# A change to a kernel

A Trainium2 kernel in Tile. Each change is traced through the code before it is run; then its result is given, and at the end why.

## The reference

~~~python
import numpy as np
import jax
import jax.numpy as jnp
def _softmax(x, axis=-1):
    return jax.nn.softmax(x, axis=axis)
def _gelu(x):
    return jax.nn.gelu(x, approximate=True)
def _silu(x):
    return jax.nn.silu(x)
def _sigmoid(x):
    return jax.nn.sigmoid(x)
def _layernorm(x, axis=-1, eps=1e-05):
    m = jnp.mean(x, axis=axis, keepdims=True)
    v = jnp.var(x, axis=axis, keepdims=True)
    return (x - m) / jnp.sqrt(v + eps)
def _scatter_add(tgt, idx, src, axis=0):
    return tgt.at[idx].add(src)
def _segment_sum(src, seg, n):
    return jax.ops.segment_sum(src, seg, n)
kernel_name = 'mk_flamingo_gated_d1_seqx_r2_639a69'
def setup_inputs(seed: int=0):
    np.random.seed(seed)
    _w = jnp.asarray
    def _rec_inputs():
        import jax
        import jax.numpy as jnp
        _rk = jax.random.key(seed)
        x = -0.000125 + 0.9999 * jax.random.normal(jax.random.fold_in(_rk, 1), (2, 1024, 2048), jnp.float32)
        _lenS = 1024 - jax.random.randint(jax.random.fold_in(_rk, 7), (2,), 0, max(1, 1024 // 4) + 1, jnp.int32)
        _lenS2 = 2048 - jax.random.randint(jax.random.fold_in(_rk, 8), (2,), 0, max(1, 2048 // 4) + 1, jnp.int32)
        _ctx_4096P = jax.random.normal(jax.random.fold_in(_rk, 11), (2, 16, 2048), jnp.float32)
        _ctx_4096c = jax.random.dirichlet(jax.random.fold_in(_rk, 511), 0.3 * jnp.ones((16,), jnp.float32), (2, 2048))
        _ctx_4096t = jnp.einsum('bsk,bkd->bsd', _ctx_4096c, _ctx_4096P)
        _ctx_4096t = _ctx_4096t * jax.lax.rsqrt(jnp.mean(jnp.square(_ctx_4096t)) + 1e-12) * 0.953939
        ctx_4096 = -5.72187e-05 + 0.999849 * (_ctx_4096t + 0.3 * jax.random.normal(jax.random.fold_in(_rk, 611), (2, 2048, 2048), jnp.float32))
        _g = jax.random.normal(jax.random.fold_in(_rk, 9001), (2, 1), jnp.float32)
        _g = jnp.sign(_g) * jnp.maximum(jnp.abs(_g), 1.0) + (_g == 0) * 1.0
        g_xattn = _g[0]
        g_ffn = _g[1]
        return (x, ctx_4096, g_xattn, g_ffn)
    x, ctx_4096, g_xattn, g_ffn = _rec_inputs()
    def _L0_xattn_setup():
        import jax, jax.numpy as jnp
        import numpy as np
        QMIN = 0.0
        QMAX = 255.0
        def fake_quant(x, scale, zp):
            s = scale.reshape(())
            z = zp.reshape(())
            q = jnp.clip(jnp.round(x / s + z), QMIN, QMAX)
            return (q - z) * s
        key = jax.random.key(seed)
        k1, k2 = jax.random.split(key)
        B, M, K, N = (4, 1024, 2048, 2048)
        x1 = jax.random.normal(k1, (B, M, K), dtype=jnp.float32)
        x2 = jax.random.normal(k2, (B, K, N), dtype=jnp.float32)
        x1_scale = jnp.full((1,), 8.0 / 255.0, dtype=jnp.float32)
        x1_zp = jnp.full((1,), 128.0, dtype=jnp.float32)
        x2_scale = jnp.full((1,), 8.0 / 255.0, dtype=jnp.float32)
        x2_zp = jnp.full((1,), 128.0, dtype=jnp.float32)
        return {'x1': x1, 'x2': x2, 'x1_scale': x1_scale, 'x1_zp': x1_zp, 'x2_scale': x2_scale, 'x2_zp': x2_zp}
    _L0_xattn_all = _L0_xattn_setup()
    _L0_xattn_in = {k: v for k, v in _L0_xattn_all.items() if k in ('x1_scale', 'x1_zp', 'x2_scale', 'x2_zp')}
    del _L0_xattn_all
    def _L0_ffn_setup():
        import jax, jax.numpy as jnp
        import numpy as np
        EPS = 1e-05
        QN, QP = (-128.0, 127.0)
        key = jax.random.key(seed)
        kx, kw = jax.random.split(key)
        x = jax.random.normal(kx, (4, 1024, 2048), dtype=jnp.float32)
        weight = jax.random.normal(kw, (2048, 2048), dtype=jnp.float32)
        return {'x': x, 'weight': weight}
    _L0_ffn_all = _L0_ffn_setup()
    _L0_ffn_in = {k: v for k, v in _L0_ffn_all.items() if k in ('weight',)}
    del _L0_ffn_all
    return {'x': x, 'ctx_4096': ctx_4096, 'g_xattn': g_xattn, 'g_ffn': g_ffn, 'L0_xattn_x1_scale': _L0_xattn_in['x1_scale'], 'L0_xattn_x1_zp': _L0_xattn_in['x1_zp'], 'L0_xattn_x2_scale': _L0_xattn_in['x2_scale'], 'L0_xattn_x2_zp': _L0_xattn_in['x2_zp'], 'L0_ffn_weight': _L0_ffn_in['weight']}
def reference(x, ctx_4096, g_xattn, g_ffn, L0_xattn_x1_scale, L0_xattn_x1_zp, L0_xattn_x2_scale, L0_xattn_x2_zp, L0_ffn_weight):
    import jax
    import jax.numpy as jnp
    def _L0_xattn_ref(x1, x2, x1_scale, x1_zp, x2_scale, x2_zp):
        import jax, jax.numpy as jnp
        import numpy as np
        QMIN = 0.0
        QMAX = 255.0
        def fake_quant(x, scale, zp):
            s = scale.reshape(())
            z = zp.reshape(())
            q = jnp.clip(jnp.round(x / s + z), QMIN, QMAX)
            return (q - z) * s
        q1 = fake_quant(x1, x1_scale, x1_zp)
        q2 = fake_quant(x2, x2_scale, x2_zp)
        return jnp.matmul(q1, q2)
    def _L0_ffn_ref(x, weight):
        import jax, jax.numpy as jnp
        import numpy as np
        EPS = 1e-05
        QN, QP = (-128.0, 127.0)
        s = QP / jnp.clip(jnp.max(jnp.abs(x), axis=-1, keepdims=True), 1e-05, None)
        q = jnp.clip(jnp.round(x * s), QN, QP)
        xq = q / s
        scale_w = 1.0 / jnp.clip(jnp.mean(jnp.abs(weight)), EPS, None)
        tw = jnp.clip(jnp.round(weight * scale_w), -1.0, 1.0)
        out = jnp.einsum('bsi,oi->bso', xq, tw) / scale_w
        return out
    x = x + jnp.tanh(g_xattn[0]) * _L0_xattn_ref(_layernorm(x, axis=-1), ctx_4096, L0_xattn_x1_scale, L0_xattn_x1_zp, L0_xattn_x2_scale, L0_xattn_x2_zp)
    x = x + jnp.tanh(g_ffn[0]) * _L0_ffn_ref(_layernorm(x, axis=-1), L0_ffn_weight)
    return x
_drawn_inputs = setup_inputs
def setup_inputs(seed=0):
    import zlib
    import numpy as np
    out = dict(_drawn_inputs(seed))
    spreads = {}
    factors = {}
    for name, (base, spread) in spreads.items():
        noise = np.random.default_rng([zlib.crc32(name.encode()), seed]).standard_normal(out[name].shape)
        drawn = base * np.exp(spread * noise) if base else spread * noise
        out[name] = jnp.asarray(drawn.astype(out[name].dtype))
    for name, factor in factors.items():
        out[name] = (out[name] * factor).astype(out[name].dtype)
    return out
~~~

## The kernel

This version passes the check below. Parts that the changes do not touch are left out, as marked.

~~~python
from contextlib import ExitStack
import concourse.bass as bass
import concourse.tile as tile
from concourse import mybir
from concourse.bass import ts
from concourse.masks import make_identity
from concourse._compat import with_exitstack
F32 = mybir.dt.float32
F16 = mybir.dt.float16
I16 = mybir.dt.int16
F8 = mybir.dt.float8e4
AF = mybir.ActivationFunctionType
ALU = mybir.AluOpType
AX = mybir.AxisListType
LN_EPS = 1e-5
Q_EPS = 1e-5
CENTER = 128.0
# ... lines 18 to 24 stand in the diff
    def step(
        self, engine, weight, due, do, rd=(), wr=(), take=None, give=(), dma=0.0, hold=0.0, port=False
    ):
        n = len(self.steps)
        after = set()
        for key in rd:
            if key in self.writer:
                after.add(self.writer[key])
        for key in wr:
            after.update(self.readers.pop(key, ()))
            if key in self.writer:
                after.add(self.writer[key])
            self.writer[key] = n
        for key in rd:
            self.readers.setdefault(key, []).append(n)
        after.discard(n)
        self.steps.append((engine, weight, due, do, after, take, tuple(give), dma, hold, port))
        return n
    def order(self, due, follow, waits, slots=None):
# ... lines 44 to 48 left out
        for n, s in enumerate(steps):
            free.setdefault(s[0], 0.0)
            open_.setdefault(s[0], [])
            if not waits[n]:
                open_[s[0]].append(n)
        slot, took, order, ends, passed = {}, {}, [], [0.0] * len(steps), []
        inf = float("inf")
        for _ in steps:
            best = None
            for engine, cand in open_.items():
                first, pick = inf, None
                for n in cand:
                    at = max(free[engine], early[n])
                    take = steps[n][5]
# ... lines 63 to 66 left out
                    if at < first - 1e-6 or (at < inf and at <= first + 1e-6 and (due[n], n) < pick):
                        first, pick = min(at, first), (due[n], n)
# ... lines 69 to 72 left out
            _, weight, _, _, _, take, give, dma, _, port = steps[n]
# ... lines 74 to 99 left out
    def latest(self, ends, passed, follow):
        steps = self.steps
        last = max(ends)
        start, back = [last] * len(steps), {s[0]: last for s in steps}
        limit = [last - (s[7] + self.LANDING if s[7] else 0.0) for s in steps]
        ahead = [list(s[4]) for s in steps]
# ... lines 106 to 134 left out
        due, best = [s[2] for s in steps], None
# ... lines 136 to 140 left out
        for n, slot in best[1]:
# ... lines 142 to 159 left out
):
    nc = tc.nc
    P = 128
    B, M, K = x.shape
    N = ctx_in.shape[2]
    O, I = weight.shape
    assert ctx_in.shape[1] == K and N == K and I == N and O == N
    MT, KT, OT = M // P, K // P, O // P
    H = 1024
    U = 512
    NQ = N // U
    PB = I // (2 * P)
    HB = KT // 2
    NTP, NWORK = 5, 4
    ctx.enter_context(tc.manual_schedule())
    const = ctx.enter_context(tc.tile_pool(name="const", bufs=1))
    psum = ctx.enter_context(tc.tile_pool(name="psum", bufs=1, space=bass.MemoryType.PSUM))
    mm = [psum.tile([P, 2 * U], F32, name=f"mm{i}") for i in range(3)]
    tr = [psum.tile([P, U], F32, name=f"tr{i}") for i in range(2)]
# ... lines 179 to 195 left out
    rs1 = scal[:, 0:1]
# ... lines 197 to 199 left out
    zc1 = scal[:, 2:3]
# ... lines 201 to 218 left out
    acc = const.tile([P, MT], F32, name="acc")
    rowg = const.tile([P, 2 * MT], F32, name="rowg")
    am = const.tile([P, 2 * MT], F32, name="am")
    ca = const.tile([P, 2 * KT * H], F16, name="ca")
    tw = const.tile([P, NQ * PB * U], I16, name="tw")
    HOME = (3, 2, 0, 1)
    resid = const.tile([P, MT, K], F32, name="resid")
    turned = const.tile([P, NTP, K], F16, name="turned")
    work = const.tile([P, NWORK, K], F16, name="work")
# ... lines 228 to 231 left out
    def in_ca(slot):
        return ca.bitcast(F32)[:, slot * 2 * H : (slot + 1) * 2 * H]
    def in_tw(slot):
        return tw.bitcast(F32)[:, slot * 2 * H : (slot + 1) * 2 * H]
    def tw_pairs(q):
        s = HOME[q]
        return tw[:, s * PB * U : (s + 1) * PB * U].rearrange("p (k o) -> p k o", k=PB)
    def tw_rows(q):
        s = HOME[q]
        w8 = tw.bitcast(F8)[:, s * 2 * PB * U : (s + 1) * 2 * PB * U]
        return w8.rearrange("p (k o j) -> p k j o", k=PB, j=2)
    def ca_keys(slot):
        return [("ca", 2 * slot), ("ca", 2 * slot + 1)]
    def tw_keys(slot):
        return [("tw", 2 * slot), ("tw", 2 * slot + 1)]
    def place_of(s):
        return (in_ca(s), ca_keys(s)) if s >= 0 else (in_tw(-1 - s), tw_keys(-1 - s))
    xrow = x.rearrange("b (t p) k -> (b t) p k", p=P)
    orow = out.rearrange("b (t p) k -> (b t) p k", p=P)
    plan = Plan({"work": NWORK, "tp": NTP, "mm": 3, "tr": 2})
    step = plan.step
    aT, qT, pm = {}, {}, {}
    taken = {}
    def res(t):
        return resid[:, t % MT, :]
    def xk(t, h=None):
        return [("x", t % MT, i) for i in ((0, 1) if h is None else (h,))]
    strip = const.tile([P, 30 * 2 * MT], F32, name="strip")
    stats6 = const.tile([P, 4, K // 512, nc.vector.BN_STATS_DIM], F32, name="stats6")
    used = [0]
    def tiny(n=1):
        used[0] += n
        return strip[:, used[0] - n : used[0]]
    def load_x(t, due, queue, halves=1, hold=0.0):
        w = K // halves
        for h in range(halves):
            def bring(h=h):
                q = nc.sync if queue == "SP" else nc.gpsimd
# ... lines 270 to 303 stand in the diff
                s["q"] = work[:, slot, :]
            nc.scalar.activation(
# ... lines 306 to 313 stand in the diff
                s["q"][:, ts(i, n)], s["q"].bitcast(I16)[:, ts(i, n)], -128.0, 127.0, ALU.max, ALU.min
            )
        def turn(h, slot):
            s["pt", h] = tr[slot].bitcast(F16).rearrange("p (c r) -> p c r", c=HB)
            for c in range(HB):
                nc.tensor.transpose(s["pt", h][:, c, :], s["q"][:, ts(h * HB + c, P)], ident)
        def copy(h, slot=None):
            if h == 0:
                d = turned[:, slot, :] if place is None else place[0]
                aT[t] = d.rearrange("p (k r) -> p k r", k=KT)
            (nc.scalar.copy if h == 0 else nc.vector.tensor_copy)(aT[t][:, ts(h, HB), :], s["pt", h])
        def turn_dma(slot):
            aT[t] = turned[:, slot, :].rearrange("p (k r) -> p k r", k=KT)
            nc.sync.dma_start_transpose(aT[t], s["q"])
        def fold(i):
            p, q = part(t), s["q"]
            if i == 0:
                nc.gpsimd.tensor_add(p, q[:, 0:U], q[:, U : 2 * U])
            elif i < 3:
                nc.gpsimd.tensor_add(p, p, q[:, ts(i + 1, U)])
            else:
                nc.gpsimd.tensor_add(p[:, 0:256], p[:, 0:256], p[:, 256:512])
                nc.gpsimd.tensor_add(p[:, 0:P], p[:, 0:P], p[:, P : 2 * P])
        def rowsum():
            p = part(t)[:, 0:P]
            nc.scalar.activation(p, p, AF.Identity, scale=g1d2, accum_out=rowg[:, t : t + 1])
# ... lines 340 to 355 stand in the diff
        q_keys = [key("q", i) for i in range(pieces)]
        if by_pe:
            by = [None, None]
# ... lines 359 to 365 stand in the diff
                    "ACT" if h == 0 else "DVE", 1.0 if h == 0 else 0.7, due - 20,
                    (lambda h: lambda slot=None: copy(h, slot))(h),
                    rd=[key("pt", h)] + ([("aT", t, 0)] if h else []),
                    wr=[("aT", t, h)] + (place[1] if place and h == 0 else []),
                    take=take, give=[by[h]],
                )
                if take:
                    taken["aT", t] = c
        else:
            taken["aT", t] = step(
                "SP", 1.3, due, turn_dma, rd=q_keys, wr=[("aT", t, 0), ("aT", t, 1)], take="tp",
                dma=2.85, port=None,
            )
# ... lines 379 to 385 stand in the diff
        else:
            step("ACT", 2.1, due + 8, rowsum_act, wr=q_keys + [("rowg", t)], give=[work_by])
    def part(t):
        o = 5 * PB * U // 2 + H + (t % 2) * U
        return tw.bitcast(F16)[:, o : o + U]
# ... lines 391 to 393 left out
    def context(b, h, kt, n, place, due, queue, add_due, hold=0.0):
        s = {}
        a = a2(kt, h * H, n * H)
        unit = ("ca", h * HB + kt // 2)
        key = ("c", b, h, kt)
        def bring(slot=None):
            s["w"] = place[0] if place else work[:, slot, :].bitcast(F32)
            src = ctx_in[b, kt * P : (kt + n) * P, ts(h, H)].rearrange("(k p) c -> p k c", p=P)
            q = nc.sync if queue == "SP" else nc.gpsimd
            q.dma_start(out=s["w"].rearrange("p (k c) -> p k c", k=n), in_=src)
        def quant():
            nc.scalar.activation(a.bitcast(I16), s["w"], AF.Identity, bias=zc2, scale=rs2)
        def clip():
            nc.vector.tensor_scalar(a, a.bitcast(I16), -128.0, 127.0, ALU.max, ALU.min)
        def add():
            r = colg.bitcast(F16)[:, ts(h, 2 * H)]
            if kt < 4:
                nc.vector.tensor_add(r, a2(0, h * H, 2 * H), a2(2, h * H, 2 * H))
            else:
                nc.vector.tensor_add(r, r, a2(kt - kt % 2, h * H, 2 * H))
        land = place[1] if place else [key]
        by = step(
            queue, 0.5, due, bring, wr=land, take=None if place else "work", dma=1.28 * n, hold=hold
        )
        step(
            "ACT", 0.4 + 0.85 * n, due, quant, rd=land, wr=[unit], give=[] if place else [by]
        )
        step("DVE", 0.1 + 0.3 * n, due, clip, wr=[unit], port=True)
# ... lines 422 to 426 left out
    def column_term(h, due):
# ... lines 428 to 437 left out
        by = [
# ... lines 439 to 444 left out
        for q in range(2):
            step(
                "ACT", 0.75, due, lambda q=q: term(q), rd=[("pc", h, 0), ("pc", h, 1)],
                wr=[("colg", h)], give=[by[q]],
            )
    def first(t, h, due):
        v = res(t)[:, ts(h, H)]
        def mult(kts, slot=None):
            if slot is not None:
                pm[t] = mm[slot]
            for kt in kts:
                for q in range(2):
                    nc.tensor.matmul(
                        pm[t][:, ts(q, U)],
                        aT[t][:, kt, :],
                        a2(kt, h * H + q * U, U),
# ... lines 461 to 463 left out
        def add():
            nc.vector.scalar_tensor_tensor(v, pm[t], g1, v, ALU.mult, ALU.add)
        by = None
        for p in range(HB):
            last = p == HB - 1 and h == 1 and ("aT", t) in taken
            n = step(
                "PE", 0.87, due, (lambda p: lambda slot=None: mult((2 * p, 2 * p + 1), slot))(p),
                rd=[("aT", t, 2 * p // HB), ("ca", h * HB + p)] + aT_keys.get(t, []),
                wr=[("pm", t)], take=None if p else "mm", give=[taken["aT", t]] if last else [],
            )
            by = n if p == 0 else by
        step("DVE", 1.36, due - 30.0, add, rd=[("pm", t)], wr=xk(t, h), give=[by])
    aT_keys = {}
    def terms(t, due):
        v = res(t)
        i = t % MT
        def add():
            nc.vector.scalar_tensor_tensor(
                v, colg, rowg[:, t : t + 1], v, ALU.add, ALU.add, accum_out=acc[:, i : i + 1]
            )
        step(
# ... lines 485 to 534 stand in the diff
        def turn(h, slot):
            s["pt", h] = tr[slot].bitcast(F16).rearrange("p (c r) -> p c r", c=HB)
            for c in range(HB):
                nc.tensor.transpose(s["pt", h][:, c, :], s["q"][:, ts(h * HB + c, P)], ident)
        def copy(h, slot=None):
            if h == 0:
                s["d"] = turned[:, slot, :].rearrange("p (k r) -> p k r", k=KT)
                qT[t] = turned[:, slot, :].rearrange("p (k j r) -> p k j r", k=PB, j=2)
            (nc.scalar.copy if h < by_act else nc.vector.tensor_copy)(
                s["d"][:, ts(h, HB), :], s["pt", h]
            )
# ... lines 546 to 570 stand in the diff
                    (lambda h: lambda slot=None: copy(h, slot))(h),
                    rd=[key("pt", h)] + ([("qT", t, 0)] if h else []), wr=[("qT", t, h)],
                    take=None if h else "tp", give=[p],
                )
                if h == 0:
                    taken["qT", t] = c
        else:
            taken["qT", t] = step(
                "SP", 1.3, due, turn_dma, rd=[key("q")], wr=[("qT", t, 0), ("qT", t, 1)], take="tp",
                give=[by], dma=2.85, port=None,
            )
    def second(t, h, due, parts, pool="mm", last=False):
        n = len({q for q, _, _, _ in parts})
        lo = parts[0][0] * U
        v = res(t)[:, lo : lo + n * U]
        def mult(q, b0, b1, slot=None):
            if slot is not None:
                pm[t] = mm[slot] if pool == "mm" else tr[slot]
            o = q * U - lo
            w8 = tw_rows(q)
            for k in range(PB):
                for j in range(2):
                    nc.tensor.matmul(
                        pm[t][:, o + b0 * P : o + b1 * P],
                        qT[t][:, k, j, :],
                        w8[:, k, j, b0 * P : b1 * P],
                        start=(k + j == 0),
                        stop=(k + j == PB),
                    )
        def add():
            nc.vector.scalar_tensor_tensor(
                v, pm[t][:, 0 : n * U], am[:, t : t + 1], v, ALU.mult, ALU.add
            )
        def store():
            q = nc.sync if t >= 2 * MT - 2 else nc.gpsimd
            q.dma_start(out=orow[t][:, lo : lo + n * U], in_=v)
        by = None
        for i, (q, b0, b1, d) in enumerate(parts):
            m = step(
                "PE", 0.865 * (b1 - b0), d,
                (lambda q, b0, b1: lambda slot=None: mult(q, b0, b1, slot))(q, b0, b1),
                rd=[("qT", t, 0), ("qT", t, 1)] + [("w", q, b) for b in range(b0, b1)], wr=[("pm", t)],
                take=None if i else pool, give=[taken["qT", t]] if last and i == len(parts) - 1 else [],
            )
            by = m if i == 0 else by
        step(
            "DVE", 0.15 + 0.61 * n, due, add, rd=[("pm", t), ("am2", t)],
            wr=xk(t, h) if n == 2 or True else [], give=[by],
        )
        step(
            "SP" if t >= 2 * MT - 2 else "POOL", 0.5, due, store, rd=xk(t, h), wr=[("out", t, lo)],
            dma=0.65 * n,
        )
    def second_scale(t, due):
        a = am[:, t : t + 1]
        step(
            "DVE", 0.2, due, lambda: nc.vector.tensor_scalar(a, a, cw, None, ALU.mult),
            rd=[("am", t), ("cw",)], wr=[("am2", t)],
        )
    def weight_load(ot, place, due, queue, hold=0.0):
        def bring():
            q = nc.sync if queue == "SP" else nc.gpsimd
            q.dma_start(out=place[0], in_=weight[ts(ot, P), :])
        step(queue, 0.5, due, bring, wr=place[1], dma=2.55, hold=hold)
    def weight_sum(ot, place, due, by_dve):
        o = wsum[:, ot : ot + 1]
        def go():
            if by_dve:
                nc.vector.tensor_reduce(o, place[0], AX.X, ALU.add, apply_absolute_value=True)
            else:
                nc.scalar.activation(junk(), place[0], AF.Abs, accum_out=o)
        step("DVE" if by_dve else "ACT", 2.3 if by_dve else 2.1, due, go, rd=place[1], wr=[("wsum", ot)])
    def weight_scale(due):
        s = {}
        def total():
            s["tot"] = tiny()
            nc.vector.reduce_sum(s["tot"], wsum, axis=AX.X)
        def spread(slot):
            s["pw"] = tr[slot]
            nc.tensor.matmul(s["pw"][:, 0:1], ones32, s["tot"], start=True, stop=True)
        def scale():
            nc.vector.tensor_scalar(mw, s["pw"][:, 0:1], 1.0 / (O * I), Q_EPS, ALU.mult, ALU.max)
            nc.vector.reciprocal(sw, mw)
            nc.vector.tensor_scalar(cw, mw, tg[:, 1:2], 1.0 / 127.0, ALU.mult, ALU.mult)
# ... lines 655 to 661 stand in the diff
            s["q"] = work[:, slot, :].bitcast(I16)
            nc.scalar.activation(s["q"], place[0], AF.Identity, scale=sw)
        def clip():
            s["w8"] = place[0].bitcast(F8)[:, 0:I]
            nc.vector.tensor_scalar(s["w8"], s["q"], -1.0, 1.0, ALU.max, ALU.min, saturate=False)
        def turn(slot):
            s["pt"] = tr[slot].bitcast(F16).rearrange("p (k r) -> p k r", k=PB)
            w16 = s["w8"].bitcast(F16)
            for k in range(PB):
                nc.tensor.transpose(s["pt"][:, k, :], w16[:, ts(k, P)], ident)
# ... lines 672 to 681 stand in the diff
            wr=[("w", q, o)] + ([] if o else tw_keys(HOME[q])), give=[p],
        )
    PAIRS = KT // 2
    arrivals = ["x0", "00", "x1", "01", "02", "x2", "03", "04", "x3", "05", "06", "07", "x4", "10"]
    arrivals += ["x5", "11", "x6", "12", "x7", "13", "14", "15", "16", "17"]
    slots = [4, 5, 6, 7, -1, -2, -4, 4, 5, 6, -1, -2, 7, -1, -2, -1]
    land = lambda i: 9.0 + 2.6 * i
    for i, what in enumerate(arrivals):
        due = land(i)
        if what[0] == "x":
            t = int(what[1])
            place = None
            if t >= 5:
                u = {5: 4, 6: 6, 7: 7}[t]
# ... lines 696 to 702 stand in the diff
    column_term(0, 60.0)
    for t in range(3):
        first(t, 0, 20.0 + 0.1 * t)
    for t in range(3, 8):
        first(t, 0, 30.0 + t)
    column_term(1, 60.0)
    last_first = (6, 7, 0, 1, 2, 3, 4, 5)
# ... lines 710 to 718 stand in the diff
    for n, (ot, s) in enumerate(zip(w_in, w_at)):
        place[ot] = place_of(s)
        due = land(len(arrivals) + n)
        weight_load(ot, place[ot], due, "SP")
        weight_sum(ot, place[ot], due - 15.0, False)
    scale_at = land(len(arrivals) + OT - 1) + 3.0
    weight_scale(scale_at)
    again = [2, 3, 0, 1, 4, 5, 6, 7, None, 2]
    for ot in range(OT):
        due = scale_at + 2.4 * ot
        if ot >= 6:
# ... lines 730 to 764 stand in the diff
            due += 2 * UNIT
    s0_end = due
    c = scale_at + 50.0
    for p in range(PAIRS):
        context(1, 0, 2 * p, 2, place_of(4 + (p + 2) % 4), c + 4.0 * p, "SP", 6.0)
    c += 38.0
    behind = (1, 2, 3, 4, 5, 6, 7, 5, 6, 7, 6, 7, 7, 7)
    for kt in range(KT):
        d = c + 2.5 * kt
        spot = None
        if kt < len(behind):
            o = HB + behind[kt]
            spot = (ca.bitcast(F32)[:, o * H : (o + 1) * H], [("ca", o)])
# ... lines 778 to 790 stand in the diff
    for t, h in order:
        first(t, h, due)
        due += 2 * UNIT
        if h == 0:
# ... lines 795 to 812 stand in the diff
    "L0_xattn_x2_scale", "L0_xattn_x2_zp", "L0_ffn_weight",
]
_OUTS = [((2, 1024, 2048), "float32")]
def kernel(**inputs):
    import numpy as _np
# ... lines 818 to 823 left out
    for name in _INS:
        a = _np.ascontiguousarray(inputs[name])
        arrays[f"in_{name}_dram"] = a
        args.append(nc.dram_tensor(f"in_{name}_dram", a.shape, _mybir.dt.from_np(a.dtype), kind="ExternalInput").ap())
    for i, (shape, dtype) in enumerate(_OUTS):
        dt = _mybir.dt.from_np(_np.dtype(dtype))
        args.append(nc.dram_tensor(f"out_{i}_dram", shape, dt, kind="ExternalOutput").ap())
# ... lines 831 to 834 left out
~~~

## The check

Each version is built for the chip and then run in the instruction-level simulator with its race detector on. The run must end, and the outputs must be finite and agree with the reference within bounds. A version can fail by a data race, a semaphore race, a deadlock, NaN or inf, wrong values, a read of memory that it has not written, or a refusal by the build. The simulator fills memory that was never written with NaN and refuses most reads of bytes that still belong to an earlier tile. Tile gives a tile its slot at its first write; tiles of one tag take their slots in the order in which the code first writes them, while other ready work may be reordered; a deadlock over slots is found when the kernel is built.

## Change 1, to the kernel above

~~~diff
--- before.py
+++ after.py
@@ -18,7 +18,7 @@
 class Plan:
     LAG = 0.15
     LANDING = 2.0
-    ROUNDS = 6
+    ROUNDS = 10
     def __init__(self, pools):
         self.pools = pools
         self.steps, self.writer, self.readers = [], {}, {}
@@ -270,34 +270,64 @@
                 q.dma_start(out=res(t)[:, ts(h, w)], in_=xrow[t][:, ts(h, w)])
             keys = xk(t) if halves == 1 else xk(t, h)
             step(queue, 0.5, due, bring, wr=keys, dma=2.55 / halves, hold=hold)
-    def rsqrt(v, sd):
+    def newton(v, sd):
         n = v.shape[1]
-        r0, e, r = tiny(n), tiny(n), tiny(n)
-        nc.vector.reciprocal(r0, sd)
-        nc.gpsimd.tensor_tensor(e, v, r0, ALU.mult)
-        nc.gpsimd.tensor_tensor(e, e, r0, ALU.mult)
-        nc.gpsimd.tensor_scalar(e, e, -0.5, 1.5, ALU.mult, ALU.add)
-        nc.gpsimd.tensor_tensor(r, e, r0, ALU.mult)
-        return r
-    def norm1(t, due, by_pe, fold_it, place=None, pieces=1):
+        r, f = tiny(n), tiny(n)
+        nc.vector.reciprocal(r, sd)
+        if n == 1:
+            nc.vector.tensor_scalar(f, v, r, r, ALU.mult, ALU.mult)
+        else:
+            nc.vector.tensor_mul(f, v, r)
+            nc.vector.tensor_mul(f, f, r)
+        nc.vector.tensor_scalar(f, f, -0.5, 1.5, ALU.mult, ALU.add)
+        return r, f
+    def norm1(group, dues, by_pe, fold_it, place=None, pieces=1):
+        n = len(group)
         s = {}
-        key = lambda *a: ("n1", t) + a
-        def stats(c):
+        key = lambda *a: ("n1", group[0]) + a
+        def stats(t, c):
             nc.vector.bn_stats(stats6[:, t % 4, c, :], res(t)[:, ts(c, 512)])
+        def aggr(j, t):
+            if j == 0:
+                s["mv"] = tiny(2 * n)
+            nc.vector.bn_aggr(s["mv"][:, ts(j, 2)], stats6[:, t % 4].rearrange("p c s -> p (c s)"))
+        def root():
+            s["sd"] = tiny(n)
+            nc.scalar.activation(s["sd"], s["ve"], AF.Sqrt)
         def var():
-            s["mv"] = tiny(2)
-            nc.vector.bn_aggr(s["mv"], stats6[:, t % 4].rearrange("p c s -> p (c s)"))
-            s["ve"] = tiny()
-            nc.vector.tensor_scalar(s["ve"], s["mv"][:, 1:2], LN_EPS, None, ALU.add)
-        def root():
-            s["sd"] = tiny()
-            nc.scalar.activation(s["sd"], s["ve"], AF.Sqrt)
+            mv = s["mv"].rearrange("p (n s) -> p s n", s=2)
+            s["mean"], s["ve"] = mv[:, 0, :], tiny(n)
+            nc.vector.tensor_scalar(s["ve"], mv[:, 1, :], LN_EPS, None, ALU.add)
         def scale():
-            r = rsqrt(s["ve"], s["sd"])
-            s["sc"], s["bi"] = tiny(), tiny()
-            nc.vector.tensor_scalar(s["sc"], r, rs1, None, ALU.mult)
-            nc.vector.tensor_scalar(s["bi"], s["mv"][:, 0:1], s["sc"], -1.0, ALU.mult, ALU.mult)
-            nc.vector.tensor_scalar(s["bi"], s["bi"], zc1, None, ALU.add)
+            r, f = newton(s["ve"], s["sd"])
+            sc, bi = s["sc"], s["bi"] = tiny(n), tiny(n)
+            if n == 1:
+                nc.vector.tensor_scalar(sc, f, r, rs1, ALU.mult, ALU.mult)
+                nc.vector.tensor_scalar(bi, s["mean"], sc, -1.0, ALU.mult, ALU.mult)
+            else:
+                nc.vector.scalar_tensor_tensor(sc, f, rs1, r, ALU.mult, ALU.mult)
+                nc.vector.scalar_tensor_tensor(bi, s["mean"], -1.0, sc, ALU.mult, ALU.mult)
+            nc.vector.tensor_scalar(bi, bi, zc1, None, ALU.add)
+        for j, t in enumerate(group):
+            for c in range(4):
+                step(
+                    "DVE", 0.69, dues[j], (lambda t, c: lambda: stats(t, c))(t, c), rd=xk(t, c // 2),
+                    wr=[("st", t % 4)],
+                )
+            step(
+                "DVE", 0.3, dues[j], (lambda j, t: lambda: aggr(j, t))(j, t), rd=[("st", t % 4)],
+                wr=[key("mv")],
+            )
+        due = dues[-1]
+        step("DVE", 0.16, due, var, rd=[key("mv")], wr=[key("ve")])
+        step("ACT", 0.2, due, root, rd=[key("ve")], wr=[key("sd")])
+        step("DVE", 1.2 if n == 1 else 1.8, due, scale, rd=[key("sd")], wr=[key("sc")])
+        for j, t in enumerate(group):
+            scales = lambda j=j: (s["sc"][:, j : j + 1], s["bi"][:, j : j + 1])
+            norm1_tile(t, due, by_pe, fold_it, place, pieces, key("sc"), scales)
+    def norm1_tile(t, due, by_pe, fold_it, place, pieces, ready, scales):
+        s = {}
+        key = lambda *a: ("n1t", t) + a
         n = K // pieces
         def quant(i, slot=None):
             if i == 0:
@@ -306,8 +336,8 @@
                 s["q"].bitcast(I16)[:, ts(i, n)],
                 res(t)[:, ts(i, n)],
                 AF.Identity,
-                bias=s["bi"],
-                scale=s["sc"],
+                bias=scales()[1],
+                scale=scales()[0],
             )
         def clip(i):
             nc.vector.tensor_scalar(
@@ -340,16 +370,11 @@
         def rowsum_act():
             q = s["q"]
             nc.scalar.activation(q, q, AF.Identity, scale=g1d2, accum_out=rowg[:, t : t + 1])
-        for c in range(4):
-            step("DVE", 0.69, due, lambda c=c: stats(c), rd=xk(t, c // 2), wr=[("st", t % 4)])
-        step("DVE", 0.45, due, var, rd=[("st", t % 4)], wr=[key("ve")])
-        step("ACT", 0.2, due, root, rd=[key("ve")], wr=[key("sd")])
-        step("DVE", 1.3, due, scale, rd=[key("sd")], wr=[key("sc")])
         work_by = None
         for i in range(pieces):
             n_ = step(
                 "ACT", 0.4 + 1.7 / pieces, due, (lambda i: lambda slot=None: quant(i, slot))(i),
-                rd=[key("sc")] + xk(t), wr=[key("q", i)], take=None if i else "work",
+                rd=[ready] + xk(t), wr=[key("q", i)], take=None if i else "work",
             )
             work_by = n_ if i == 0 else work_by
             step("DVE", 0.1 + 0.6 / pieces, due, lambda i=i: clip(i), wr=[key("q", i)], port=True)
@@ -359,7 +384,7 @@
             for h in range(2):
                 by[h] = step(
                     "PE", 0.5, due - 50, (lambda h: lambda slot: turn(h, slot))(h),
-                    rd=q_keys[:1] if h == 0 and pieces > 1 else q_keys, wr=[key("pt", h)], take="tr",
+                    rd=(q_keys + [key("pt", 0)]) if h else q_keys[:1], wr=[key("pt", h)], take="tr",
                 )
                 take = "tp" if place is None and h == 0 else None
                 c = step(
@@ -379,7 +404,7 @@
         if fold_it:
             for i in range(4):
                 step(
-                    "POOL", 1.3, due, lambda i=i: fold(i), rd=q_keys, wr=[("part", t % 2)],
+                    "POOL", 1.3, due, lambda i=i: fold(i), rd=q_keys + [key("pt", 1)], wr=[("part", t % 2)],
                     give=[work_by] if i == 2 else (), port=True,
                 )
             step("ACT", 0.4, due + 14, rowsum, wr=[("part", t % 2), ("rowg", t)])
@@ -485,50 +510,89 @@
             "DVE", 2.4, due, add, rd=[("colg", 0), ("colg", 1), ("rowg", t)],
             wr=xk(t) + [("acc", i)],
         )
-    def norm2(t, due, by_pe, hold=0.0, by_act=1):
+    def norm2(group, dues, by_pe, hold=0.0, by_act=1):
+        n = len(group)
         s = {}
-        v = res(t)
-        i = t % MT
-        key = lambda *a: ("n2", t) + a
-        def mean():
-            s["nm"] = tiny()
-            nc.vector.tensor_scalar(s["nm"], acc[:, i : i + 1], -1.0 / N, None, ALU.mult)
-            s["s2"], s["m2"] = tiny(2), tiny(2)
-        def square(h, slot):
-            s["dev", h] = work[:, slot, :].bitcast(F32)
+        key = lambda *a: ("n2", group[0]) + a
+        def mean(j, t):
+            i = t % MT
+            if j == 0:
+                s["nm"], s["s2"], s["m2"] = tiny(n), tiny(2 * n), tiny(2 * n)
+            nc.vector.tensor_scalar(
+                s["nm"][:, j : j + 1], acc[:, i : i + 1], -1.0 / N, None, ALU.mult
+            )
+        def square(j, t, h, slot):
+            s["dev", t, h] = work[:, slot, :].bitcast(F32)
+            k = h * n + j
             nc.scalar.activation(
-                s["dev", h], v[:, ts(h, H)], AF.Square, bias=s["nm"], accum_out=s["s2"][:, h : h + 1]
-            )
-        def most(h):
-            nc.vector.tensor_reduce(s["m2"][:, h : h + 1], s["dev", h], AX.X, ALU.max)
+                s["dev", t, h], res(t)[:, ts(h, H)], AF.Square, bias=s["nm"][:, j : j + 1],
+                accum_out=s["s2"][:, k : k + 1],
+            )
+        def most(j, t, h):
+            k = h * n + j
+            nc.vector.tensor_reduce(s["m2"][:, k : k + 1], s["dev", t, h], AX.X, ALU.max)
         def var():
-            vm = s["vm"] = tiny(2)
-            s2, m2 = s["s2"], s["m2"]
-            nc.vector.tensor_scalar(vm[:, 0:1], s2[:, 0:1], s2[:, 1:2], 1.0 / N, ALU.add, ALU.mult)
-            nc.vector.tensor_scalar(vm[:, 0:1], vm[:, 0:1], LN_EPS, None, ALU.add)
-            nc.vector.tensor_scalar(vm[:, 1:2], m2[:, 0:1], m2[:, 1:2], 1e-30, ALU.max, ALU.max)
+            vm = s["vm"] = tiny(2 * n)
+            s2, m2, ve, big = s["s2"], s["m2"], vm[:, 0:n], vm[:, n : 2 * n]
+            if n == 1:
+                nc.vector.tensor_scalar(ve, s2[:, 0:1], s2[:, 1:2], 1.0 / N, ALU.add, ALU.mult)
+                nc.vector.tensor_scalar(ve, ve, LN_EPS, None, ALU.add)
+                nc.vector.tensor_scalar(big, m2[:, 0:1], m2[:, 1:2], 1e-30, ALU.max, ALU.max)
+            else:
+                nc.vector.tensor_add(ve, s2[:, 0:n], s2[:, n : 2 * n])
+                nc.vector.tensor_scalar(ve, ve, 1.0 / N, LN_EPS, ALU.mult, ALU.add)
+                nc.vector.tensor_max(big, m2[:, 0:n], m2[:, n : 2 * n])
+                nc.vector.tensor_scalar(big, big, 1e-30, None, ALU.max)
         def root():
-            s["sd"] = tiny(2)
+            s["sd"] = tiny(2 * n)
             nc.scalar.activation(s["sd"], s["vm"], AF.Sqrt)
         def scale():
             vm = s["vm"]
-            r = rsqrt(vm, s["sd"])
-            a = am[:, t : t + 1]
-            nc.vector.tensor_scalar(a, vm[:, 1:2], r[:, 1:2], r[:, 0:1], ALU.mult, ALU.mult)
+            r, f = newton(vm, s["sd"])
+            nc.vector.tensor_mul(r, r, f)
+            a = am[:, group[0] : group[0] + n]
+            nc.vector.tensor_mul(a, r[:, 0:n], r[:, n : 2 * n])
+            nc.vector.tensor_mul(a, a, vm[:, n : 2 * n])
             nc.vector.tensor_scalar(a, a, Q_EPS, None, ALU.max)
-            f = s["f"] = tiny()
+            f, bi = s["f"], s["bi"] = tiny(n), tiny(n)
             nc.vector.reciprocal(f, a)
-            nc.vector.tensor_scalar(f, f, 127.0, r[:, 0:1], ALU.mult, ALU.mult)
-            s["bi"] = tiny()
-            nc.vector.tensor_scalar(s["bi"], s["nm"], f, None, ALU.mult)
+            nc.vector.scalar_tensor_tensor(f, f, 127.0, r[:, 0:n], ALU.mult, ALU.mult)
+            nc.vector.tensor_mul(bi, s["nm"], f)
+        for j, t in enumerate(group):
+            step(
+                "DVE", 0.16, dues[j], (lambda j, t: lambda: mean(j, t))(j, t), rd=[("acc", t % MT)],
+                wr=[key("nm", t)] + ([key("first")] if j == 0 else []), hold=hold,
+            )
+            for h in range(2):
+                by = step(
+                    "ACT", 1.34, dues[j], (lambda j, t, h: lambda slot: square(j, t, h, slot))(j, t, h),
+                    rd=[key("nm", t), key("first")] + xk(t, h), wr=[key("s2", t, h)], take="work",
+                )
+                step(
+                    "DVE", 1.22, dues[j], (lambda j, t, h: lambda: most(j, t, h))(j, t, h),
+                    rd=[key("s2", t, h)], wr=[key("m2", t, h)], give=[by],
+                )
+        due = dues[-1]
+        all_ = [key("m2", t, h) for t in group for h in range(2)]
+        step("DVE", 0.5 if n == 1 else 0.7, due, var, rd=all_, wr=[key("vm")])
+        step("ACT", 0.2, due, root, rd=[key("vm")], wr=[key("sd")])
+        step("DVE", 2.6, due, scale, rd=[key("sd")], wr=[key("f")] + [("am", t) for t in group])
+        for j, t in enumerate(group):
+            scales = lambda j=j: (s["f"][:, j : j + 1], s["bi"][:, j : j + 1])
+            pe = by_pe if isinstance(by_pe, bool) else by_pe[j]
+            norm2_tile(t, due, pe, by_act, key("f"), scales)
+    def norm2_tile(t, due, by_pe, by_act, ready, scales):
+        s = {}
+        v = res(t)
+        key = lambda *a: ("n2t", t) + a
         def quant(slot):
             s["q"] = work[:, slot, :]
             nc.scalar.activation(
                 s["q"].bitcast(I16).rearrange("p (k j c) -> p k j c", j=2, c=P),
                 v.rearrange("p (k c j) -> p k j c", j=2, c=P),
                 AF.Identity,
-                bias=s["bi"],
-                scale=s["f"],
+                bias=scales()[1],
+                scale=scales()[0],
             )
         def cast():
             nc.vector.tensor_copy(s["q"], s["q"].bitcast(I16))
@@ -546,25 +610,14 @@
         def turn_dma(slot):
             qT[t] = turned[:, slot, :].rearrange("p (k j r) -> p k j r", k=PB, j=2)
             nc.sync.dma_start_transpose(turned[:, slot, :].rearrange("p (k r) -> p k r", k=KT), s["q"])
-        step(
-            "DVE", 0.16, due, mean, rd=[("acc", i)], wr=[key("nm")], hold=hold,
-        )
-        for h in range(2):
-            by = step(
-                "ACT", 1.33, due, (lambda h: lambda slot: square(h, slot))(h),
-                rd=[key("nm")] + xk(t, h), wr=[key("dev", h)], take="work",
-            )
-            step("DVE", 1.22, due, lambda h=h: most(h), rd=[key("dev", h)], wr=[key("m2", h)], give=[by])
-        step("DVE", 0.5, due, var, rd=[key("m2", 0), key("m2", 1)], wr=[key("vm")])
-        step("ACT", 0.2, due, root, rd=[key("vm")], wr=[key("sd")])
-        step("DVE", 2.2, due, scale, rd=[key("sd")], wr=[key("f"), ("am", t)])
-        by = step("ACT", 2.25, due, quant, rd=[key("f")] + xk(t), wr=[key("q")], take="work")
+        by = step("ACT", 2.25, due, quant, rd=[ready] + xk(t), wr=[key("q")], take="work")
         step("DVE", 0.69, due, cast, wr=[key("q")], port=True)
         if by_pe:
             for h in range(2):
                 p = step(
-                    "PE", 0.5, due - 50, (lambda h: lambda slot: turn(h, slot))(h), rd=[key("q")],
-                    wr=[key("pt", h)], take="tr", give=[by] if h else [],
+                    "PE", 0.5, due - 50, (lambda h: lambda slot: turn(h, slot))(h),
+                    rd=[key("q")] + ([key("pt", 0)] if h else []), wr=[key("pt", h)], take="tr",
+                    give=[by] if h else [],
                 )
                 c = step(
                     "ACT" if h < by_act else "DVE", 1.0 if h < by_act else 0.7, due - 20,
@@ -655,7 +708,7 @@
         step("DVE", 0.2, due - 100, total, rd=[("wsum", ot) for ot in range(OT)], wr=[("tot",)])
         by = step("PE", 0.3, due - 100, spread, rd=[("tot",)], wr=[("pw",)], take="tr")
         step("DVE", 0.6, due - 100, scale, rd=[("pw",)], wr=[("sw",), ("cw",)], give=[by])
-    def weight_quant(ot, place, due, by_act):
+    def weight_quant(ot, place, due, by_act, by_dma):
         s = {}
         key = lambda *a: ("wq", ot) + a
         def quant(slot):
@@ -672,10 +725,19 @@
         def copy():
             d = tw_pairs(ot // 4)[:, :, ts(ot % 4, P)]
             (nc.scalar.copy if by_act else nc.vector.tensor_copy)(d, s["pt"].bitcast(I16))
+        def turn_dma():
+            d = tw_pairs(ot // 4)[:, :, ts(ot % 4, P)]
+            nc.sync.dma_start_transpose(d, s["w8"].bitcast(I16))
         by = step("ACT", 2.1, due, quant, rd=place[1] + [("sw",)], wr=[key("q")], take="work")
         step("DVE", 1.24, due, clip, rd=[key("q")], wr=place[1], give=[by], port=True)
+        q, o = ot // 4, ot % 4
+        if by_dma:
+            step(
+                "SP", 1.3, due, turn_dma, rd=place[1] + ([("w", q, 0)] if o else []),
+                wr=[("w", q, o)] + ([] if o else tw_keys(HOME[q])), dma=1.5, port=None,
+            )
+            return
         p = step("PE", 0.6, due - 30.0, turn, rd=place[1], wr=[key("pt")], take="tr")
-        q, o = ot // 4, ot % 4
         step(
             "ACT" if by_act else "DVE", 1.0 if by_act else 0.7, due, copy,
             rd=[key("pt")] + ([("w", q, 0)] if o else []),
@@ -696,7 +758,7 @@
                 place = (tw.bitcast(F16)[:, u * 2 * H : (u + 1) * 2 * H], [("tw", u)])
                 aT_keys[t] = [("tw", u)]
             load_x(t, due, "SP", 2 if t == 0 else 1, due - 9.0)
-            norm1(t, due, True, True, place, 2 if t == 0 else 1)
+            norm1([t], [due], True, True, place, 2 if t == 0 else 1)
         else:
             h, p = int(what[0]), int(what[1])
             context(0, h, 2 * p, 2, place_of(slots.pop(0)), due, "SP", 50.0 if h == 0 else 20.0, due - 9.0)
@@ -710,9 +772,9 @@
     for n, t in enumerate(last_first):
         due = 81.0 + 6.9 * n
         first(t, 1, due)
-        terms(t, due - 20.0 + (t > 3) * 80.0)
-        if t < 4:
-            norm2(t, due, True, by_act=2)
+        terms(t, due - 20.0 + (n > 3) * 40.0)
+        if n in (1, 3):
+            norm2([t - 1, t], [due - 6.9, due], n == 3, by_act=2)
     w_in = list(range(6, OT)) + [0, 1, 4, 5, 2, 3]
     w_at = [-1, -2, 0, 1, 2, 3, -1, -2, 0, 1, 2, 3, -1, -2, 0, 1]
     place = {}
@@ -730,35 +792,37 @@
             s = again[ot - 6]
             place[ot] = (colg, [("colg", 0), ("colg", 1)]) if s is None else place_of(s)
             weight_load(ot, place[ot], due - 10.0, "SP")
-        weight_quant(ot, place[ot], due, ot < 8 or ot % 2 == 1)
+        weight_quant(ot, place[ot], due, ot < 8 or ot % 2 == 1, ot > 5)
     UNIT = 3.46
     s0 = 140.0
-    parts = {(t, h): [] for t in range(3) for h in range(2)}
+    ahead, fourth = last_first[:3], last_first[3]
+    parts = {(t, h): [] for t in ahead for h in range(2)}
     due = s0
-    three = []
+    four = []
     for q in range(NQ):
         if q == 0:
             for o in range(4):
-                for t in range(3):
+                for t in ahead:
                     parts[t, 0].append((q, o, o + 1, due))
                     due += UNIT / 4
         else:
-            for t in range(3):
+            for t in ahead:
                 parts[t, q // 2].append((q, 0, 4, due))
                 due += UNIT
-        three.append((q, due))
+        four.append((q, due))
         due += UNIT
-    for t in range(4):
+    for t in last_first[:4]:
         second_scale(t, s0)
     for h in range(2):
-        for t in range(3):
+        for t in ahead:
             second(t, h, parts[t, h][-1][3], parts[t, h], last=h == 1)
-        for q, d in three[2 * h : 2 * h + 2]:
-            second(3, h, d, [(q, 0, 4, d)], pool="tr", last=q == NQ - 1)
-    mid = due
-    for t in range(4, 8):
-        norm2(t, s0 + 24.0 + 8.0 * (t - 4), True, hold=s0 + 10.0)
-    for t in range(4, 8):
+        for q, d in four[2 * h : 2 * h + 2]:
+            second(fourth, h, d, [(q, 0, 4, d)], pool="tr", last=q == NQ - 1)
+    for n, t in enumerate(last_first[4:]):
+        if n % 2:
+            d = s0 + 24.0 + 8.0 * n
+            norm2([t - 1, t], [d - 8.0, d], False, hold=s0 + 10.0)
+    for t in last_first[4:]:
         second_scale(t, due)
         for h in range(2):
             second(t, h, due, [(2 * h, 0, 4, due), (2 * h + 1, 0, 4, due + UNIT)], last=h == 1)
@@ -778,13 +842,15 @@
         context(1, 1, kt, 1, spot, d, "SP", 6.0, hold=0.0 if spot else d - 4.0)
     column_term(0, s0_end - 4.0)
     column_term(1, s0_end + 6.0)
-    def batch1_tile(t):
-        n = t - MT
-        due = s0_end - 40.0 + 8.0 * n if n < 4 else s0_end + 25.0 + 10.0 * (n - 4)
-        load_x(t, due, "SP", hold=due - 20.0)
-        norm1(t, due, n < 4, False)
-    for t in range(MT, MT + 4):
-        batch1_tile(t)
+    def batch1_tiles(group):
+        dues = []
+        for t in group:
+            n = t - MT
+            dues.append(s0_end - 40.0 + 8.0 * n if n < 4 else s0_end + 25.0 + 10.0 * (n - 4))
+            load_x(t, dues[-1], "SP", hold=dues[-1] - 20.0)
+        norm1(group, dues, False, False)
+    for t in (MT, MT + 2):
+        batch1_tiles([t, t + 1])
     due = s0_end
     order = [(t, h) for h in range(2) for t in range(MT, MT + 4)]
     order += [(t, h) for t in range(MT + 4, 2 * MT) for h in range(2)]
@@ -795,18 +861,17 @@
             continue
         terms(t, due)
         n = t - MT
-        if n < 4:
-            batch1_tile(t + 4)
-        if n >= 4:
-            k = t - 4
-            norm2(k, due - 8.0, False)
+        if n in (1, 3):
+            batch1_tiles([t + 3, t + 4])
+        if n in (5, 7):
+            norm2([t - 5, t - 4], [due - 16.0, due - 8.0], False)
     for t in range(MT, 2 * MT):
         second_scale(t, due - 1.0)
         for h in range(2):
             second(t, h, due, [(2 * h, 0, 4, due), (2 * h + 1, 0, 4, due + UNIT)], last=h == 1)
             due += 2 * UNIT
-        if t + 4 < 2 * MT:
-            norm2(t + 4, due - 8.0, False)
+        if t + 4 < 2 * MT and t % 2:
+            norm2([t + 3, t + 4], [due - 16.0, due - 8.0], False)
     plan.give_out()
 _INS = [
     "x", "ctx_4096", "g_xattn", "g_ffn", "L0_xattn_x1_scale", "L0_xattn_x1_zp",
~~~

### Trace

1. Hunks in order.
- `ROUNDS` goes 6 to 10: search effort only.
- `rsqrt` becomes `newton`: GpSimd work moves to VectorE, on `strip` columns.
- `norm1` takes a group. It touches `stats6`, `strip` and key `("n1", group[0])`. The per-tile part becomes `norm1_tile`, with pools `work`, `tr`, `tp`.
- The PE turn and `fold` gain reads of `pt` keys.
- `norm2` is grouped likewise and writes an `am` slice.
- `weight_quant` gains `by_dma`: an SP transpose into `tw` for `ot > 5`.
- The schedule uses pairs. `ahead` is (6,7,0), `fourth` is 1, and batch 1 uses DMA transposes throughout.

2. Does `strip` overflow? It has 30*2*8 = 480 columns. Norm1 takes 2n (mv), n (sd), n (ve), 2n (newton), 2n (sc, bi): 8n, so 128 over 16 tiles. Norm2 takes n+2n+2n for nm, s2 and m2, 2n for vm, 2n for sd, 4n in newton and 2n at the end: 15n, so 240. With `tot` that is 369. The old count was 9 and 17 per tile, or 417. It shrinks.

3. Newton with n=1: `tensor_scalar(f, v, r, r, MULT, MULT)` gives v*r², then -0.5f+1.5. The new estimate is r*f. Norm1 forms `sc` = f*r*rs1, matching the old product. For n=2, `(f*rs1)*r` is the same. The bias is -mean*sc + zc1 in both branches. The two pointer scalars are both fp32, so the shared dtype register is satisfied.

4. Layout of `mv`: `aggr` writes columns 2j and 2j+1. `"p (n s) -> p s n"` makes row 0 the means (columns 0, 2) and row 1 the variances (1, 3). `s["mean"]` is set in `var`, which reads `key("mv")`. Allocation at j=0 precedes j=1 because both write `key("mv")`. Groups {8,9}, {10,11}, {12,13}, {14,15} use distinct `t % 4` slots inside a pair, and the next stats on a slot waits for the aggregate that reads `("st", t % 4)`.

5. Norm2 columns: k = h*n + j. For n=2, h=0 fills 0,1 and h=1 fills 2,3; `ve` = s2[0:2]+s2[2:4] sums the halves per tile, and `big` takes their maximum. `vm` is [ve0, ve1, big0, big1], and `sd` has the same shape. `r*f` gives all reciprocal roots. `a` = rs(ve)*rs(big)*big = sqrt(big)/sqrt(ve), the old value. Then f = 127*r/a and bi = nm*f. Correct for every column.

6. Are the `am` slices contiguous tiles? `last_first` = (6,7,0,1,2,3,4,5). At n=1, t=7: [6,7]. At n=3, t=1: [0,1]. In the later loop the pairs are [2,3] and [4,5]. Batch 1: t=13 gives [8,9], t=15 gives [10,11], t=9 in the last loop gives [12,13], t=11 gives [14,15]. All sixteen appear once. `second_scale` then changes one column in place after `("am", t)`, when `f` was already formed inside `scale`.

7. Is any step built before its producer? `batch1_tiles([t+3, t+4])` at t=9 gives [12,13] and at t=11 gives [14,15], both before `first(12, 0)`. `norm2([12,13])` is added in iteration t=9, before `second(12, ...)`. Pair [8,9] is added at (13,1), after both `terms`. Tiles (6,7,0,1) are normalised before `second` reads their `qT`.

8. Can `mean` for j=1 run before j=0 creates `s["nm"]`? Its step has `rd=[("acc", t % MT)]` and writes only `key("nm", t)`, while `key("first")` is written at j=0 and read only by the squares. No edge orders the two means. If the planner took j=1 first, the trace would stop on a missing name. The initial due of j=0 is lower, its step number is lower, and its `terms` is due earlier; both are on VectorE. The ranking `(due[n], n)` favours j=0, though `latest` revises dues and is partly left out. This remains a possible fault with no evident trigger.

9. Grouped squares: four may want `work`, which has four slots. Each is returned by its `most`, which depends on its own square alone. `var` needs no slot, so pairing holds none while waiting for its partner.

10. `tp` has five slots. Batch 0 puts aT of 0..4 there and 5,6,7 in `tw`. The first(·,1) order 6,7,0,1,... needs no new slot, so 0 and 1 free slots for qT. qT tiles then need only the weights, and weights need no `tp`. In batch 1 at most four aT wait on contexts plus resident qT; `second` for a held qT needs no later aT. No forced cycle appears.

11. `tw` homes: q=0 uses slot 3, units 6 and 7, where aT of 6 and 7 live. `wr=tw_keys(HOME[0])` follows the `aT_keys` reads of first(6,1) and first(7,1). q=1 uses units 4 and 5, after tile 5's last read. q=2 uses slot 0, which holds weight row 4; its transpose reads `place[1]` first.

12. PE turns: h=0 reads `q_keys[:1]`. With two pieces, piece 0 is columns 0..1023, exactly the h=0 blocks; h=1 reads all. `fold` now also waits for `pt` 1, so `give=[work_by]` follows both PE reads. The only fold users have `by_pe` True, so the key exists.

13. DMA transpose of weights: source `s["w8"].bitcast(I16)` is 2048 fp8 bytes = [128,1024] 2-byte elements. The destination is [128, 8, 128] int16, row step 512 elements, start (ot%4)*256 bytes, a multiple of 32. It is in SBUF and issued from SP, with no cast. The Trainium skill's DMA page asks for 2-byte types, naming bf16 and fp16; int16 has the width, and a refusal of it is not shown. Block k lands as out[p,k,r] = in[r,128k+p], equal to the PE path. The fp8 pair order stays intact in each 16-bit unit.

14. Ordering of that transpose: ot=6 reads `("w", 1, 0)`, set by ot=4, so the home is already cleared; ot=8 and 12 write `tw_keys`. A reload into `place[1]` follows the read. All transposes come from SP, one stream, and Tile adds the semaphores, so the silent corruption of two streams does not arise.

15. Weighing: arithmetic, columns and pools close. What stays open is the int16 strided transpose at build and the missing edge between the means. The riskiest new access is the transpose into `tw_pairs(q)`, closed by `rd=place[1] + ([("w", q, 0)] if o else [])` together with `wr=[("w", q, o)] + ([] if o else tw_keys(HOME[q]))`. The forecast is a pass, with a build refusal as the chief alternative.

Verdict before the run: it passes the check (chance of passing: 77 in 100).

### Result

The version passed the check. It also gave the right result on a Trainium2 chip.

## Why change 1 passed

A near version produced NaN or inf:

~~~text
NonfiniteError: tr1_67 has 45343 nan elements, 34.593963623046875%
~~~

From that version to this one:

~~~diff
--- before.py
+++ after.py
@@ -385,5 +385,5 @@
                 by[h] = step(
                     "PE", 0.5, due - 50, (lambda h: lambda slot: turn(h, slot))(h),
-                    rd=q_keys[:1] if h == 0 and pieces > 1 else q_keys, wr=[key("pt", h)], take="tr",
+                    rd=(q_keys + [key("pt", 0)]) if h else q_keys[:1], wr=[key("pt", h)], take="tr",
                 )
                 take = "tp" if place is None and h == 0 else None
@@ -405,5 +405,5 @@
             for i in range(4):
                 step(
-                    "POOL", 1.3, due, lambda i=i: fold(i), rd=q_keys, wr=[("part", t % 2)],
+                    "POOL", 1.3, due, lambda i=i: fold(i), rd=q_keys + [key("pt", 1)], wr=[("part", t % 2)],
                     give=[work_by] if i == 2 else (), port=True,
                 )
@@ -616,6 +616,7 @@
             for h in range(2):
                 p = step(
-                    "PE", 0.5, due - 50, (lambda h: lambda slot: turn(h, slot))(h), rd=[key("q")],
-                    wr=[key("pt", h)], take="tr", give=[by] if h else [],
+                    "PE", 0.5, due - 50, (lambda h: lambda slot: turn(h, slot))(h),
+                    rd=[key("q")] + ([key("pt", 0)] if h else []), wr=[key("pt", h)], take="tr",
+                    give=[by] if h else [],
                 )
                 c = step(
~~~

The tightest place is the return of a `work` slot. In `norm2_tile` the h=1 turn carries `give=[by] if h else []`, while the h=0 turn reads the same `s["q"]`. In the folded `norm1_tile` path the third `fold` gives `work_by`, and both turns read that tile. The planner orders the readers of a tile only by key edges, so each giver must have an edge from every other reader.

The passing version has `key("pt", 0)` in the h=1 turn's reads and `key("pt", 1)` in the fold's. The chain is turn 0, turn 1, then fold.

The near version lacked those edges. A giver could be placed first, the slot handed to another tile's square, quant or load, and a turn emitted afterwards would transpose foreign bits. As fp16, raw int16 values -1 to -1023 or parts of fp32 words can be NaN. The message fits: a `tr` tile seen as fp16 has 128*1024 = 131072 elements, and 45343 of them is 34.594%. It names only `tr1_67`, so which of the two paths failed is not shown.

The first kernel had the same unguarded reads and passed; no key edge protected it, so its planned order must have kept the slot intact. That order is not printed. The deciding rule comes from the code: `order` follows keys and slot gives only.

The trace in hindsight. Step 12 decided most of it: it traced fold's `give=[work_by]` to a place after both PE reads. It stopped at `norm1_tile`; the same hazard in `norm2_tile`, where h=1 gives `by`, was never closed. The recount gives 128 + 240 + 1 = 369 strip columns against 417 before, and all sixteen `am` columns are covered once. The pass settles step 13's doubt: the int16 strided transpose builds and is right on the chip. It also shows step 8's missing edge between the two `mean` steps did not bite in this order; the passing version still lacks that edge. Steps 8 and 10 leaned partly on planner lines left out.

To carry over. When a planner orders steps by declared keys and one step returns a slot, check that this step has an edge from every other reader of the slot, sibling half-tile reads included. A change of costs, dues or grouping can expose a missing edge that an earlier order hid.
